# A change to a kernel

A Trainium2 kernel in raw Bass. Each change is traced through the code before it is run; then its result is given, and at the end why.

## The inputs

From the reference program:

~~~python
kernel_name = 'mk_adj_preln_d4_adj_128_d39bb3'
~~~

The reference program's inputs, by name, type and shape:

~~~text
x: float32 [8192, 128]
adj: float32 [8192, 8192]
L0_gnn_t: float32 [1]
L0_gnn_alpha: float32 [1]
L0_gnn_W: float32 [128, 128]
L0_gnn_b: float32 [128]
L1_gnn_W: float32 [128, 128]
L2_gnn_W: float32 [128, 128]
L2_gnn_b: float32 [128]
L3_gnn_W: float32 [128, 128]
L3_gnn_b: float32 [128]
~~~

## The kernel

This version passes the check below. Parts that the changes do not touch are left out, as marked.

~~~python
import concourse.bass as bass
from concourse import mybir
from contextlib import ExitStack
P = 128
TPG = 4
GROUP = TPG * P
PIECE = 512
SLOTS = 4
TOPK = 32
PREFIX = 64
NEAR = 4
HALFK = 16
ROUNDS_ALL = TOPK // 8
LIST = 1 + 2 * HALFK
# ... lines 15 to 19 left out
NAT = 4
CT = 4
SGG = 2
LN_EPS = 1e-5
# ... lines 24 to 29 left out
AX = mybir.AxisListType
RMAX = bass.bass_isa.ReduceOp.max
FAR_BELOW = -3.0e38
class Steps:
    def __init__(self, engine, semaphore, carrier):
        self.engine, self.semaphore, self.carrier = engine, semaphore, carrier
        self.base, self.turn, self.per, self.k = 0, None, 0, 0
    def value(self, k):
        return self.base + k if self.turn is None else self.turn * self.per + (self.base + k)
    def mark(self, instruction):
        instruction.then_inc(self.semaphore, 1)
        self.k += 1
        return self.k
    def settle(self, k=None, tell=None):
        self.engine.wait_ge(self.semaphore, self.value(self.k if k is None else k))
        if tell is not None:
            self.engine.sem_inc(tell, 1)
        elif self.turn is not None:
            self.engine.sem_inc(self.carrier, 1)
    def link(self, instruction, tell=None):
        self.mark(instruction)
        self.settle(tell=tell)
    def enter(self, turn, per):
        self.base, self.turn, self.per, self.k = self.base + self.k, turn, per, 0
    def leave(self, turns):
        assert self.k == self.per, (self.k, self.per)
        self.base, self.turn, self.k = self.base + turns * self.per, None, 0
def build(nc, x, adj, alpha, w0, b0, w1, w2, b2, w3, b3, out):
    N = x.shape[0]
    NT = N // P
    NG = NT // TPG
    NPC = N // PIECE
    BPP = PIECE // P
    NP = NT // 2
    K4 = NPC // SLOTS
    NSG = NG // SGG
    TSG = TPG * SGG
    SGW = GROUP * SGG
    CHUNKS = NT // CT
    ROW = P + 1
# ... lines 70 to 76 stand in the diff
    KROWS = 2
    NEAR_STEPS = (2, 5, 8, 11, 13, 15)
    GBS = 6
    assert NPC % SLOTS == 0 and CT == BPP and NSG == 8 and NEAR * PIECE == 2 * SGW and sum(NEAR_IN + NEAR_AFTER) == NT
    x_v = x.rearrange("(t p) f -> p t f", p=P)
    out_v = out.rearrange("(t p) f -> p t f", p=P)
    adj_v = adj.rearrange("(g r p) (c x) -> g c p r x", p=P, r=TPG, x=PIECE)
    adj_rows = adj.rearrange("(t p) n -> t p n", p=P)
    HEAD = PREFIX + 1
# ... lines 86 to 92 left out
    with ctx:
        def sb(name, shape, dt=fp32):
# ... lines 95 to 99 left out
        X = sb("X", [P, NT, P])
        HB = sb("HB", [P, NT, ROW])
        H = HB[:, :, 0:P]
        GR = sb("GR", [P, NT, ROW])
        G = GR[:, :, 0:P]
        AGG = H
        D = sb("D", [P, 9 * 1024])
        PIECES = sb("PIECES", [P, max(SLOTS * TPG * PIECE, N)])
        ATS = sb("ATS", [P, NAT, 2 * GROUP])
        AT = [ATS[:, i, :] for i in range(NAT)]
        HT = sb("HT", [P, 2, GROUP])
        agg4 = sb("agg4", [P, TPG, P])
        wnat = agg4[:, 0:2, :]
        iota = sb("iota", [P, PIECE])
        e4 = sb("e4", [P, 2, TPG])
        junk_rows = sb("junk_rows", [P, P])
        ident = sb("ident", [P, P])
        W = [sb(f"W{i}", [P, P]) for i in range(4)]
        bias = sb("bias", [P, 3, P])
        alph = sb("alph", [P, 2])
        IDX = sb("IDX", [P, NT, LIST], u16)
        idx_now = [sb(f"idx_now{i}", [P, 1 + HALFK], u32) for i in range(2)]
        OWNM = sb("OWNM", [P, NT])
        own4 = sb("own4", [P, TPG])
        RS = sb("RS", [P, NT])
        DEN = sb("DEN", [P, NT])
        FLAGS = sb("FLAGS", [P, 3, NT])
        CTL = sb("CTL", [1, 4, NT], i32)
        sm = sb("sm", [P, 14, NT])
# ... lines 129 to 132 left out
        s4 = sb("s4", [P, 10, TPG])
# ... lines 134 to 136 left out
        nothing = sb("nothing", [P, 1 + HALFK])
# ... lines 138 to 141 left out
        eps_col = sb("eps_col", [P, 1])
        pieces = [PIECES[:, i * TPG * PIECE:(i + 1) * TPG * PIECE].rearrange("p (r x) -> p r x", r=TPG)
# ... lines 144 to 162 left out
        CW = NPC * 8
        at = [0]
        def part(n):
            at[0] += n
# ... lines 167 to 173 stand in the diff
        zcum = part(TPG * PREFIX).rearrange("p (r k) -> p r k", r=TPG)
        ones = part(PREFIX)
        top = part(TPG * TOPK).rearrange("p (r k) -> p r k", r=TPG)
        topm = part(TPG * TOPK).rearrange("p (r k) -> p r k", r=TPG)
        topd = part(TPG * TOPK).rearrange("p (r k) -> p r k", r=TPG)
        KEY = [part(TPG * PIECE).rearrange("p (r x) -> p r x", r=TPG) for _ in range(NKEY)]
        psT = [pb(f"psT{i}", [P, 2 * GROUP]) for i in range(2)]
        psU = pb("psU", [P, 2 * GROUP])
        psA, psN = psU[:, 0:GROUP], psU[:, GROUP:2 * GROUP]
# ... lines 183 to 188 stand in the diff
            return (psA, psN)[h][:, 0:2 * ROW].rearrange("p (r f) -> p r f", f=ROW)
        junk_tile = junk_rows[:, :]
        banks = [[psT[i][:, 0:GROUP], psT[i][:, GROUP:2 * GROUP], (psA, psN)[i]] for i in range(2)]
        def acc(i, r):
# ... lines 193 to 208 left out
        pick_step = sem("pick_step")
        act_step = sem("act_step")
        piece_loaded = [sem(f"piece_loaded{i}") for i in range(SLOTS)]
# ... lines 212 to 229 left out
        from_act = sem("from_act")
# ... lines 231 to 244 left out
        pj_taken = sem("pj_taken")
# ... lines 246 to 276 left out
        HALF = [slice(0, NT // 2), slice(NT // 2, NT)]
        UNITS = NG
        STORED = 16 * (PAIRS // NAT)
        def pause(count):
            for _ in range(count):
                yield
# ... lines 283 to 288 stand in the diff
            return 16 * (NG * K4 + q // SLOTS + 1)
        @block.sync
        def _(sp):
            sp.dma_start(X[:, :, :], x_v).then_inc(s_load, 16)
            sp.dma_start(wnat[:, 0, :], w0).then_inc(s_load, 16)
            sp.dma_start(wnat[:, 1, :], w2).then_inc(s_load, 16)
            sp.dma_start(W[1][:, :], w1).then_inc(s_load, 16)
            sp.dma_start(W[3][:, :], w3).then_inc(s_load, 16)
            for n, b in enumerate((b0, b2, b3)):
                sp.dma_start(bias[:, n, :], b.partition_broadcast(P)).then_inc(s_load, 16)
            sp.dma_start(alph[:, 0:1], alpha.partition_broadcast(P)).then_inc(s_load, 16)
# ... lines 300 to 306 left out
                        sp.sem_inc(carrier["sp"], 1)
# ... lines 308 to 312 left out
            def store_pairs(n):
                for K in (2 * n, 2 * n + 1):
                    sp.wait_ge(pair_copied, K + 1)
                    sp.dma_start(turned[K // NP, K % NP, :, :], AT[K % NAT]).then_inc(pair_stored[K % NAT], 16)
            for n in range(NPIECES):
                if n >= SLOTS:
                    store_pairs(n - SLOTS)
                    sp.wait_ge(pair_transposed, 2 * (n - SLOTS + 1))
                    sp.wait_ge(masked, 2 * (n - SLOTS + 1))
                    if (n - SLOTS) % NPC == 0:
                        sp.wait_ge(scanned, 2 * (n - SLOTS) + 1)
                sp.dma_start(pieces[n % SLOTS], adj_v[n // NPC, n % NPC, :, :, :]).then_inc(piece_loaded[n % SLOTS], 16)
# ... lines 325 to 335 left out
                        sp.sem_inc(carrier["sp"], 1)
                        sp.dma_start(ring[0][:, 0, :], base_v[bass.ds(t, 1), :, :]).then_inc(extra_loaded, 16)
                        sp.wait_ge(extra_reduced, t + 1)
                        sp.sem_inc(carrier["sp"], 1)
                        sp.dma_start(base_v[bass.ds(t, 1), :, :], GB[:, 0, :]).then_inc(extra_stored, 16)
                        sp.wait_ge(extra_stored, t * 16 + 16)
                        sp.sem_inc(carrier["sp"], 1)
# ... lines 343 to 359 left out
            for k in range(2):
                sp.wait_ge(x_done, k + 1)
                sp.dma_start(out_v[:, HALF[k], :], X[:, HALF[k], :]).then_inc(s_out, 16)
            sp.wait_ge(s_out, 32)
        @block.gpsimd
        def _(pool):
            pool.memset(ident[:, :], 0.0).then_inc(s_ident, 1)
            pool.wait_ge(s_ident, 1)
            pool.affine_select(out=ident[:, :], in_=ident[:, :], compare_op=ALU.not_equal, fill=1.0,
                               base=0, pattern=[[-1, P]], channel_multiplier=1).then_inc(ident_ready, 1)
            pool.iota(own4[:, :], [[P, TPG]], base=1, channel_multiplier=1,
                      allow_small_or_imprecise_dtypes=True).then_inc(ident_ready, 1)
            pool.iota(iota[:, :], [[1, PIECE]], base=1, channel_multiplier=0,
                      allow_small_or_imprecise_dtypes=True).then_inc(ident_ready, 1)
            pool.memset(nothing[:, :], float(PREFIX)).then_inc(extra_constants, 1)
            pool.memset(IDXG[:, :, :], PREFIX).then_inc(extra_constants, 1)
            pool.wait_ge(extra_constants, 2)
# ... lines 377 to 383 stand in the diff
                    key = KEY[n % NKEY][:, r, :]
                    if r % KROWS == 0:
                        pool.wait_ge(masked, 2 * n + r // KROWS + 1)
                    pool.tensor_tensor(key, key, iota[:, :], ALU.mult).then_inc(keyed, 1)
            pool.wait_ge(flags_ready, 1)
            pool.partition_all_reduce(FLAGR[:, :, :].rearrange("p a t -> p (a t)"),
                                      FLAGS[:, :, :].rearrange("p a t -> p (a t)"), P, RMAX)\
# ... lines 391 to 440 left out
        def _(pe):
# ... lines 442 to 444 left out
            nc.tensor.transpose(psX[:, P:2 * P], wnat[:, 1, :], ident[:, :]).then_inc(weights_transposed, 1)
            def project(n, w):
                with pe.Fori(0, NG // 2) as i:
                    for h in range(2):
                        pe.wait_ge(staged, i * 2 + (n * NG + h + 1))
                        for r in range(TPG):
                            last = nc.tensor.transpose(psT[h][:, r * P:(r + 1) * P],
                                                       AT[h][:, r * P:(r + 1) * P], ident[:, :])
                        last.then_inc(stage_read, 1)
                    for h, ps in enumerate((psX, psY)):
                        pe.wait_ge(hT_copied, i * 2 + (n * NG + h + 1))
                        pe.wait_ge(proj_out, i * 2 + (n * NG + h + 1))
                        for r in range(TPG):
                            last = nc.tensor.matmul(ps[:, r * P:(r + 1) * P],
                                                    AT[h][:, GROUP + r * P:GROUP + (r + 1) * P], W[w][:, :],
                                                    start=True, stop=True)
                        last.then_inc(projected, 1)
            def turn_pair(K):
                n, h = K // 2, K % 2
                if h == 0:
                    pe.wait_ge(piece_loaded[n % SLOTS], 16 * (n // SLOTS + 1))
                if K >= 2:
                    pe.wait_ge(pair_copied, K - 1)
                for b in range(2):
                    x0 = h * 2 * P + b * P
                    for r in range(TPG):
                        last = nc.tensor.transpose(psT[h][:, b * GROUP + r * P:b * GROUP + (r + 1) * P],
                                                   pieces[n % SLOTS][:, r, x0:x0 + P], ident[:, :])
                last.then_inc(pair_transposed, 1)
            def add_pair(K):
                g, k = K // NP, K % NP
                pe.wait_ge(pair_copied, K + 1)
                if g and k == 0:
                    pe.wait_ge(agg_copied, g)
                for b in range(2):
                    j = 2 * k + b
                    for r in range(TPG):
                        last = nc.tensor.matmul(sum4(r), AT[K % NAT][:, b * GROUP + r * P:b * GROUP + (r + 1) * P],
                                                HB[:, j, :], start=(j == 0 and r % 2 == 0),
                                                stop=(j == NT - 1 and r % 2 == 1))
# ... lines 485 to 501 stand in the diff
                turn_pair(0)
                pe.wait_ge(pass_ready, 1)
                for K in range(PAIRS):
                    if K + 1 < PAIRS:
                        turn_pair(K + 1)
                    add_pair(K)
# ... lines 508 to 517 stand in the diff
                for r in range(TPG):
                    last = nc.tensor.transpose(psX[:, r * P:(r + 1) * P], AGG[:, u * TPG + r, :], ident[:, :])
                last.then_inc(pj_turned, 1)
            def project_h2(u):
                pe.wait_ge(pj_copied, UNITS + u + 1)
                pe.wait_ge(pj_taken, UNITS + u)
                if u == SGG:
                    pe.wait_ge(prefix_ready, 1)
                for r in range(TPG):
                    last = nc.tensor.matmul(psY[:, r * P:(r + 1) * P], HT[:, u % 2, r * P:(r + 1) * P], W[2][:, :],
                                            start=True, stop=True)
                last.then_inc(pj_out, 1)
            def turn_prefix():
                pe.wait_ge(pj_taken, UNITS + 1)
# ... lines 532 to 534 left out
            def turn_prefix_back():
                pe.wait_ge(pj_taken, UNITS + SGG)
                pe.wait_ge(prefix_scanned, 1)
                nc.tensor.transpose(psY[0:PREFIX, P:2 * P], pfx[:, 1, :], ident[:, :]).then_inc(prefix_n, 1)
            def turned_pass():
                pe.wait_ge(pair_copied, PAIRS)
                pe.wait_ge(agg_copied, NG)
                for s in range(NSG):
                    for k in range(NP):
                        q = s * NP + k
                        pe.wait_ge(piece_loaded[q % SLOTS], loaded(q))
# ... lines 546 to 551 left out
                        for b in range(2):
                            j = 2 * k + b
                            for r in range(TSG):
                                last = nc.tensor.matmul(acc(s % 2, r), wide[q % SLOTS][:, b, r * P:(r + 1) * P],
                                                        GR[:, j, :], start=(j == 0 and opens(r)),
                                                        stop=(j == NT - 1 and closes(r)))
                        last.then_inc(piece_multiplied, 1)
                        if s == 0:
                            first, end = PREPS[-1]
                            for u in range(first, end):
# ... lines 562 to 568 stand in the diff
                                if k == k0 + 2 * (u % 2):
                                    turn_h2(u)
                                if k == k0 + 1 + 2 * (u % 2):
                                    project_h2(u)
# ... lines 573 to 579 left out
            def chunk_products():
                for c in range(CHUNKS):
                    pe.wait_ge(tiles_made, (c + 1) * CT)
                    for s in range(NSG):
# ... lines 584 to 586 left out
                        for kk in range(2):
                            q = PIECES_L1 + 2 * m + kk
                            pe.wait_ge(piece_loaded[q % SLOTS], loaded(q))
                            for b in range(2):
# ... lines 591 to 595 left out
                                for r in range(TSG):
                                    last = nc.tensor.matmul(acc(m % 2, r), wide[q % SLOTS][:, b, r * P:(r + 1) * P],
                                                            Hc[c % 2][:, jj, :], start=(jj == 0 and opens(r)),
                                                            stop=(jj == CT - 1 and closes(r)))
                            last.then_inc(piece_multiplied, 1)
            def project_out():
                for u in range(NG):
                    pe.wait_ge(out_scaled, u // (NG // 2) + 1)
# ... lines 604 to 624 left out
        def _(act):
# ... lines 626 to 630 left out
            def job(out, in_, func, **kw):
                wait_job()
                nc.scalar.activation(out, in_, func, **kw).then_inc(from_act, 1)
            def project(n):
                with act.Fori(0, NG // 2) as i:
                    for h in range(2):
                        act.wait_ge(stage_read, i * 2 + (n * NG + h + 1 + 2))
                        act.wait_ge(projected, i * 2 + (n * NG + h + 1))
# ... lines 639 to 641 left out
            def copy_pair(K):
                act.wait_ge(pair_transposed, K + 1)
                if K >= NAT:
                    act.wait_ge(pair_used, K - NAT + 1)
                    act.wait_ge(pair_stored[K % NAT], 16 * (K // NAT))
                nc.scalar.activation(AT[K % NAT], psT[K % 2][:, :], ACT.Copy).then_inc(pair_copied, 1)
            def mask(K):
                n, rows = K // 2, slice(K % 2 * KROWS, (K % 2 + 1) * KROWS)
                act.wait_ge(piece_loaded[n % SLOTS], 16 * (n // SLOTS + 1))
                if n >= NKEY:
                    act.wait_ge(scanned, K - 2 * NKEY + 1)
                nc.scalar.activation(KEY[n % NKEY][:, rows, :], pieces[n % SLOTS][:, rows, :], ACT.Sign)\
                    .then_inc(masked, 1)
            def copy_sums(g):
# ... lines 656 to 658 left out
                for h in range(2):
                    t = g * TPG + 2 * h
                    nc.scalar.activation(RS[:, t:t + 2], sum4_rows(h)[:, :, P], ACT.Copy)
                    last = nc.scalar.activation(agg4[:, 2 * h:2 * h + 2, :], sum4_rows(h)[:, :, 0:P], ACT.Copy,
# ... lines 663 to 672 stand in the diff
                for t in tiles:
                    square(0, t)
                    if t % 2:
# ... lines 676 to 682 stand in the diff
                    square(2, t)
                    if t % TPG == TPG - 1:
                        u = t // TPG
                        act.wait_ge(pj_turned, u + 1)
# ... lines 687 to 692 stand in the diff
                wait_job()
                for t in tiles:
                    square(3, t)
                    if t % 2:
# ... lines 697 to 707 stand in the diff
                    g, k = K // NP, K % NP
                    copy_pair(K)
                    mask(K)
                    if g and k == 0:
                        copy_sums(g - 1)
                        for first, end in PREPS:
                            if end == g:
# ... lines 715 to 727 left out
            def take_sums(s):
                act.wait_ge(piece_multiplied, SLOTS + (s + 1) * NP)
                for r in range(TSG):
                    t = s * TSG + r
                    st.mark(nc.scalar.activation(junk_tile, acc(s % 2, r)[:, 0:P], ACT.Square,
                                                 accum_out=sm[:, 2, t:t + 1]))
                    st.settle()
                for n, (first, end) in enumerate(SPANS):
                    ts = slice(s * TSG + first, s * TSG + end)
                    nc.scalar.activation(DEN[:, ts], acc_rows(s % 2, n)[:, :, P], ACT.Copy)
                    last = nc.scalar.activation(AGG[:, ts, :], acc_rows(s % 2, n)[:, :, 0:P], ACT.Copy)
                last.then_inc(sg_copied, 1)
            def l1_rows(s):
                first, end = s, s + 1
# ... lines 742 to 873 left out
        def _(dve):
# ... lines 875 to 878 left out
            def S(k, ts=slice(0, NT)):
                return sm[:, k, ts]
            def tell_act(n=1):
                asked[0] += n
                dve.sem_inc(for_act, n)
            def answered():
                dve.wait_ge(from_act, asked[0])
# ... lines 886 to 888 left out
            def by_row(a, n=NT):
                return a.unsqueeze(2).to_broadcast([P, n, P])
# ... lines 891 to 910 left out
            def artanh_asks(y, ts=slice(0, NT)):
                a, q = S(12, ts), S(11, ts)
                link(v.tensor_scalar(q, y, -1.0, 1.0, ALU.mult, ALU.add))
                link(v.reciprocal(q, q))
                link(v.scalar_tensor_tensor(a, y, 1.0, q, ALU.add, ALU.mult))
                tell_act()
            def artanh_ends(out, y, ts=slice(0, NT)):
                q, y2, m = S(11, ts), S(10, ts), S(9, ts)
                link(v.tensor_tensor(y2, y, y, ALU.mult))
                link(v.tensor_scalar(q, y2, 1.0 / 13, None, ALU.mult))
                for k in (11, 9, 7, 5, 3):
                    link(v.scalar_tensor_tensor(q, q, 1.0 / k, y2, ALU.add, ALU.mult))
                link(v.scalar_tensor_tensor(q, q, 1.0, y, ALU.add, ALU.mult))
                link(v.tensor_scalar(m, y, 0.25, None, ALU.is_lt))
                answered()
                link(v.scalar_tensor_tensor(q, S(13, ts), -0.5, q, ALU.mult, ALU.add))
                link(v.tensor_tensor(q, q, m, ALU.mult))
                link(v.scalar_tensor_tensor(out, S(13, ts), 0.5, q, ALU.mult, ALU.add))
# ... lines 929 to 931 left out
            def project(n, src, dest):
                def stage(i, h):
                    dve.wait_ge(stage_read, i * 2 + (n * NG + h + 1))
                    dve.sem_inc(carrier["dve"], 1)
                    v.tensor_copy(AT[h][:, 0:GROUP], tiles_of(src, i * 2 + h)).then_inc(staged, 1)
                def take(i, h, g):
                    dve.wait_ge(projected, i * 2 + (n * NG + h + 1 + 2))
                    dve.sem_inc(carrier["dve"], 1)
                    ps = (psX, psY)[h][:, :].rearrange("p (r f) -> p r f", f=P)
                    v.tensor_copy(g, ps).then_inc(proj_out, 1)
                for h in range(2):
                    stage(0, h)
                with dve.Fori(0, NG // 2 - 1) as i:
                    for h in range(2):
                        stage(i + 1, h)
                    for h in range(2):
                        take(i, h, tiles_of(dest, i * 2 + h))
# ... lines 949 to 978 stand in the diff
                pk.settle()
                yield
# ... lines 981 to 991 stand in the diff
                        for r in range(TPG):
                            pk.mark(v.max(top[:, r, to + rd * 8:to + rd * 8 + 8], keys[:, r, part_of]))
                        pk.settle()
                        yield
                        if rd + 1 < HALFK // 8:
                            for r in range(TPG):
                                pk.mark(v.match_replace(keys[:, r, part_of], top[:, r, to + rd * 8:to + rd * 8 + 8],
# ... lines 999 to 1050 stand in the diff
                     tell=x_updated)
# ... lines 1052 to 1059 stand in the diff
                link(v.tensor_scalar(T(0), T(0), -1.0 / P, None, ALU.mult))
                link(v.tensor_tensor(G[:, ts, :], X[:, ts, :], by_row(T(0), n), ALU.add))
                tell_act()
                yield from pause(n // 2 + 5)
                answered()
                link(v.tensor_scalar(T(0), T(0), 1.0 / P, LN_EPS, ALU.mult, ALU.add))
                tell_act()
                yield from pause(5)
                answered()
                link(v.reciprocal(T(1), T(1)))
                link(v.scalar_tensor_tensor(G[:, ts, :], G[:, ts, :], 0.0, by_row(T(1), n), ALU.max, ALU.mult),
# ... lines 1071 to 1112 stand in the diff
                for n in range(NPIECES):
                    g, c = n // NPC, n % NPC
                    if c == 0:
                        if g:
                            for _ in picks:
# ... lines 1118 to 1120 left out
                            for first, end in PREPS:
                                if end == g:
                                    for _ in prep:
                                        pass
# ... lines 1125 to 1131 stand in the diff
                        for r in range(h * KROWS, (h + 1) * KROWS):
                            last = v.max(cand[g % 2][:, r, c, :], KEY[n % NKEY][:, r, :])
                        last.then_inc(scanned, 1)
                    for _ in range(2):
# ... lines 1136 to 1150 left out
            def general_form():
                STEPS = 3 * ROUNDS_ALL + 5
                any_general = dve.value_load(CTL[0:1, 3, 0:1], min_val=0, max_val=1)
                with dve.If(any_general > 0):
                    ge = Steps(dve, general_step, carrier["dve"])
                    with dve.Fori(0, NT) as t:
# ... lines 1157 to 1159 left out
                        with dve.If(general > 0):
                            ge.enter(t, STEPS)
                            row = D[:, 0:N]
# ... lines 1163 to 1235 left out
            def l1_rows(s):
# ... lines 1237 to 1239 left out
                def T(k):
                    return S(k, ts)
# ... lines 1242 to 1311 left out
                for u in range(2 * first, 2 * end):
                    dve.wait_ge(pj_out, UNITS + u + 1)
                    v.tensor_tensor(AGG[:, u * TPG:(u + 1) * TPG, :], psY[:, :].rearrange("p (r f) -> p r f", f=P),
                                    group_bias(1), ALU.add).then_inc(pj_taken, 1)
                if first == 0:
                    dve.wait_ge(prefix_copied, 1)
                    link(v.tensor_tensor_scan(pfx[:, 1, :], pfx[:, 0, :], pfx[:, 0, :], FAR_BELOW, ALU.max, ALU.max),
                         tell=prefix_scanned)
# ... lines 1320 to 1331 left out
            def add_sums(c, s):
                m = c * NSG + s
                dve.wait_ge(piece_multiplied, SLOTS + PIECES_L1 + 2 * (m + 1))
                if c:
                    dve.wait_ge(sums_added, m - NSG + 1)
                for n, (first, end) in enumerate(SPANS):
                    sums = GR[:, s * TSG + first:s * TSG + end, :]
                    if c == 0:
                        last = v.tensor_copy(sums, acc_rows(m % 2, n))
                    else:
                        last = v.tensor_tensor(sums, acc_rows(m % 2, n), sums, ALU.add)
                last.then_inc(sums_added, 1)
            pk = Steps(dve, pick_step, carrier["dve"])
            dve.sem_inc(row_used, 1)
            link(v.memset(eps_col[:, :], LN_EPS))
            link(v.memset(HB[:, :, P], 1.0))
            dve.wait_ge(s_load, LOADS)
            dve.wait_ge(ident_ready, 3)
            dve.wait_ge(extra_constants, 3)
            link(v.tensor_scalar(alph[:, 1:2], alph[:, 0:1], -1.0, 1.0, ALU.mult, ALU.add))
            layernorm()
# ... lines 1353 to 1358 stand in the diff
            link(v.tensor_scalar(ctlf[:, 2, :], FLAGR[0:1, 2, :], 0.0, None, ALU.is_gt))
            link(v.tensor_scalar(ctlf[:, 3, :], ctlf[:, 2, :], float(HALFK), None, ALU.mult))
            for k in range(2):
                link(v.tensor_tensor(ctlf[:, k, :], FLAGR[0:1, k, :], ctlf[:, 3, :], ALU.max))
                link(v.tensor_scalar(CTL[:, k, :], ctlf[:, k, :], 1.0, float(HALFK), ALU.max, ALU.min))
            link(v.tensor_copy(CTL[:, 2, :], ctlf[:, 2, :]))
            link(v.tensor_reduce(CTL[:, 3, 0:1], ctlf[:, 2, :], AX.X, ALU.max), tell=ctl_ready)
# ... lines 1366 to 1442 left out
~~~

## The check

Each version is built for the chip and then run in the instruction-level simulator with its race detector on. The run must end, and the outputs must be finite and agree with the reference within bounds. A version can fail by a data race, a semaphore race, a deadlock, NaN or inf, wrong values, a read of memory that it has not written, or a refusal by the build. The simulator fills memory that was never written with NaN and refuses most reads of bytes that still belong to an earlier tile. The race detector takes semaphore waits and drains, with what follows from them, as order. Queue order serves between TensorE's matmuls and transposes, except in the row-tile case below; on another engine it does not order a compute instruction's write after an earlier compute instruction's read, whatever the distance. It also counts as data races, when nothing orders them, two engines on one PSUM bank and 32-partition quadrant, reads included; two matmuls from different row tiles of one tiling mode into one bank and quadrant; and two Pool instructions in which different Q7 cores both read or both write the same 16 partitions, the cores being counted from each operand's start partition. A wait on an engine's compute instruction covers its earlier compute instructions. Most reads of SBUF or PSUM bytes last written under another tensor's name are refused, padding included.

## Change 1, to the kernel above

~~~diff
--- before.py
+++ after.py
@@ -70,7 +70,8 @@
     SPANS = [(0, 3), (3, 6), (6, 8)]
     NEAR_IN = [0, 0, 6, 6, 6, 6, 6, 2]
     NEAR_AFTER = [0, 4, 6, 6, 6, 6, 4, 0]
-    PREPS = [(0, 4), (4, 7), (7, 10), (10, 13), (13, 16)]
+    PREPS = [(0, 3), (3, 6), (6, 9), (9, 12), (12, 16)]
+    UNIT_GAP = 10
     PAIRS = NG * NP
     NPIECES = NG * NPC
     NKEY = 3
@@ -167,7 +168,7 @@
             assert at[0] <= D.shape[1]
             return D[:, at[0] - n:at[0]]
         cand = [part(TPG * CW).rearrange("p (r c e) -> p r c e", r=TPG, e=8) for _ in range(2)]
-        cbase = part(NPC)
+        cbase = part(TPG * NPC)
         pos = part(TPG * CW).rearrange("p (r c e) -> p r c e", r=TPG, e=8)
         keys = part(TPG * CW).rearrange("p (r k) -> p r k", r=TPG)
         zero = part(TPG * PREFIX).rearrange("p (r k) -> p r k", r=TPG)
@@ -183,6 +184,16 @@
         psX = pb("psX", [P, GROUP])
         psY = pb("psY", [P, GROUP])
         halves = [psN, psA]
+        scratch = [0]
+        def narrow(n):
+            scratch[0] += n
+            assert scratch[0] <= psY.shape[1]
+            return psY[:, scratch[0] - n:scratch[0]]
+        s4p = narrow(10 * TPG).rearrange("p (k r) -> p k r", r=TPG)
+        e4p = narrow(2 * TPG).rearrange("p (k r) -> p k r", r=TPG)
+        basep = narrow(TPG * NPC)
+        ownp = narrow(TPG)
+        smp = narrow(14 * 12).rearrange("p (k t) -> p k t", t=12)
         def sum4(r):
             return (psA, psN)[r // 2][:, (r % 2) * ROW:(r % 2 + 1) * ROW]
         def sum4_rows(h):
@@ -283,6 +294,8 @@
         FULL_A = 16 * (1 + HALFK)
         FULL_B = 16 * HALFK
         PIECES_L1 = NSG * NP
+        def prep_rows(first, end):
+            return sm[:, :, first * TPG:end * TPG] if end == NG else smp[:, :, 0:(end - first) * TPG]
         def tiles_of(A, g):
             return A[:, bass.ds(g * TPG, TPG)]
         def loaded(q):
@@ -377,7 +390,7 @@
             pool.memset(pfxn[PREFIX:HEAD, :], FAR_BELOW).then_inc(extra_constants, 1)
             pool.wait_ge(pass_ready, 1)
             pool.memset(ones, 1.0).then_inc(pick_constants, 1)
-            pool.iota(cbase, [[PIECE, NPC]], base=0, channel_multiplier=0,
+            pool.iota(cbase, [[0, TPG], [PIECE, NPC]], base=0, channel_multiplier=0,
                       allow_small_or_imprecise_dtypes=True).then_inc(pick_constants, 1)
             for n in range(NPIECES):
                 for r in range(TPG):
@@ -485,17 +498,19 @@
                 last.then_inc(pair_used, 1)
             def turn_h1(u, b):
                 pe.wait_ge(h1_ready, b + 1)
-                if u:
+                if u and b < len(PREPS) - 1:
+                    pe.wait_ge(pj_taken, u)
+                elif u:
                     pe.wait_ge(pj_copied, u)
                 for r in range(TPG):
                     last = nc.tensor.transpose(psX[:, r * P:(r + 1) * P], G[:, u * TPG + r, :], ident[:, :])
                 last.then_inc(pj_turned, 1)
-            def project_h1(u):
+            def project_h1(u, b):
                 pe.wait_ge(pj_copied, u + 1)
                 if u:
                     pe.wait_ge(pj_taken, u)
                 for r in range(TPG):
-                    last = nc.tensor.matmul(psY[:, r * P:(r + 1) * P], HT[:, u % 2, r * P:(r + 1) * P], W[1][:, :],
+                    last = nc.tensor.matmul((psX if b < len(PREPS) - 1 else psY)[:, r * P:(r + 1) * P], HT[:, u % 2, r * P:(r + 1) * P], W[1][:, :],
                                             start=True, stop=True)
                 last.then_inc(pj_out, 1)
             def adjacency_pass():
@@ -508,10 +523,10 @@
                     for b, (first, end) in enumerate(PREPS[:-1]):
                         turned_from = end * NP + 20 + 2 * (end - first)
                         for u in range(first, end):
-                            if K == turned_from + 4 * (u - first):
+                            if K == turned_from + UNIT_GAP * (u - first):
                                 turn_h1(u, b)
-                            if K == turned_from + 4 * (u - first) + 6:
-                                project_h1(u)
+                            if K == turned_from + UNIT_GAP * (u - first) + 5:
+                                project_h1(u, b)
             def turn_h2(u):
                 pe.wait_ge(h2_ready, u + 1)
                 pe.wait_ge(pj_copied, UNITS + u)
@@ -562,7 +577,7 @@
                                 if k == 9 + 2 * (u - first):
                                     turn_h1(u, len(PREPS) - 1)
                                 if k == 10 + 2 * (u - first):
-                                    project_h1(u)
+                                    project_h1(u, len(PREPS) - 1)
                         if s:
                             k0 = 20 if s <= 2 else 24
                             for u in range(2 * (s - 1), 2 * s):
@@ -663,10 +678,11 @@
                                                 scale=alph[:, 0:1])
                 last.then_inc(agg_copied, 1)
             def prepare(first, end):
-                ts = slice(first * TPG, end * TPG)
                 tiles = range(first * TPG, end * TPG)
+                rows = prep_rows(first, end)
                 def square(row, t):
-                    st.mark(nc.scalar.activation(junk_tile, G[:, t, :], ACT.Square, accum_out=sm[:, row, t:t + 1]))
+                    k = t - first * TPG
+                    st.mark(nc.scalar.activation(junk_tile, G[:, t, :], ACT.Square, accum_out=rows[:, row, k:k + 1]))
                     st.settle()
                 yield from pause(10)
                 wait_job()
@@ -676,7 +692,7 @@
                         yield
                 st.settle(tell=from_act)
                 yield from pause(5)
-                job(sm[:, 1, ts], sm[:, 0, ts], ACT.Sqrt)
+                job(rows[:, 1, :], rows[:, 0, :], ACT.Sqrt)
                 yield from pause(5)
                 wait_job()
                 for t in tiles:
@@ -687,6 +703,8 @@
                         if u >= 2:
                             act.wait_ge(pj_out, u - 1)
                         nc.scalar.activation(HT[:, u % 2, :], psX[:, :], ACT.Copy).then_inc(pj_copied, 1)
+                        if end < NG:
+                            yield from pause(UNIT_GAP - TPG)
                     yield
                 st.settle(tell=from_act)
                 yield from pause(8)
@@ -697,11 +715,11 @@
                         yield
                 st.settle(tell=from_act)
                 yield from pause(6)
-                job(sm[:, 2:4, ts], sm[:, 2:4, ts], ACT.Sqrt)
+                job(rows[:, 2:4, :], rows[:, 2:4, :], ACT.Sqrt)
                 yield from pause(6)
-                job(sm[:, 13, ts], sm[:, 12, ts], ACT.Ln)
+                job(sm[:, 13, first * TPG:end * TPG], rows[:, 12, :], ACT.Ln)
                 yield from pause(8)
-                job(sm[:, 5, ts], sm[:, 5, ts], ACT.Tanh)
+                job(rows[:, 5, :], rows[:, 5, :], ACT.Tanh)
             def adjacency_pass():
                 prep = iter(())
                 for K in range(PAIRS):
@@ -949,30 +967,34 @@
                 for h in range(2):
                     take(NG // 2 - 1, h, dest[:, (NG - 2 + h) * TPG:(NG - 1 + h) * TPG, :])
                 dve.wait_ge(proj_out, (n + 1) * NG + 2)
+            def small_of(g):
+                return s4p if g < NG - 1 else s4
             def pick(g):
                 found = cand[g % 2]
+                sp = small_of(g)
                 cf, pf = [a.rearrange("p r c e -> p (r c e)") for a in (found, pos)]
-                base = cbase.unsqueeze(2).to_broadcast([P, NPC, 8])
+                base = basep if g < NG - 1 else cbase
                 kf = keys.rearrange("p r k -> p (r k)")
                 posk = pos.rearrange("p r c e -> p r (c e)")
                 near, far = slice(0, NEAR * 8), slice(NEAR * 8, CW)
                 lists = ((near, 0), (far, HALFK))
                 for r in range(TPG):
                     pk.mark(v.tensor_tensor_scan(zcum[:, r, :], ones, zero[:, r, :], 0.0, ALU.mult, ALU.add))
-                pk.mark(v.tensor_scalar(s4[:, 5, :], s4[:, 6, :], 0.0, None, ALU.is_lt))
+                pk.mark(v.tensor_scalar(sp[:, 5, :], sp[:, 6, :], 0.0, None, ALU.is_lt))
                 pk.settle()
                 yield
-                for r in range(TPG):
-                    pk.mark(v.tensor_tensor(keys[:, r, :].rearrange("p (c e) -> p c e", e=8), found[:, r, :, :], base,
-                                            ALU.add))
+                pk.mark(v.tensor_tensor(kf.rearrange("p (k e) -> p k e", e=8), cf.rearrange("p (k e) -> p k e", e=8),
+                                        base.unsqueeze(2).to_broadcast([P, TPG * NPC, 8]), ALU.add))
+                pk.mark(v.tensor_scalar(own4[:, :], ownp if g < NG - 1 else own4[:, :],
+                                        float(g * GROUP) if g < NG - 1 else float(GROUP), None, ALU.add))
                 pk.mark(v.tensor_scalar(pf, cf, 0.0, None, ALU.is_gt))
                 pk.settle()
                 yield
-                pk.mark(v.tensor_reduce(s4[:, 0, :], found[:, :, :, 7], AX.X, ALU.max))
+                pk.mark(v.tensor_reduce(sp[:, 0, :], found[:, :, :, 7], AX.X, ALU.max))
                 pk.mark(v.tensor_tensor(kf, kf, pf, ALU.mult))
                 pk.settle()
                 yield
-                pk.mark(v.tensor_reduce(s4[:, 1, :], posk, AX.X, ALU.add))
+                pk.mark(v.tensor_reduce(sp[:, 1, :], posk, AX.X, ALU.add))
                 for r in range(2):
                     pk.mark(v.scalar_tensor_tensor(keys[:, r, :], keys[:, r, :], own4[:, r:r + 1], keys[:, r, :],
                                                    ALU.not_equal, ALU.mult))
@@ -981,11 +1003,10 @@
                 for r in range(2, TPG):
                     pk.mark(v.scalar_tensor_tensor(keys[:, r, :], keys[:, r, :], own4[:, r:r + 1], keys[:, r, :],
                                                    ALU.not_equal, ALU.mult))
-                pk.mark(v.tensor_scalar(s4[:, 2, :], s4[:, 1, :], -1.0, float(TOPK), ALU.mult, ALU.add))
+                pk.mark(v.tensor_scalar(sp[:, 2, :], sp[:, 1, :], -1.0, float(TOPK), ALU.mult, ALU.add))
                 pk.settle()
                 yield
                 pk.mark(v.tensor_scalar(pf, kf, 0.0, None, ALU.is_gt))
-                pk.mark(v.tensor_scalar(own4[:, :], own4[:, :], float(GROUP), None, ALU.add))
                 pk.settle()
                 for rd in range(HALFK // 8):
                     for part_of, to in lists:
@@ -999,52 +1020,52 @@
                                                         keys[:, r, part_of], 0.0))
                             pk.settle()
                             yield
-                pk.mark(v.tensor_reduce(s4[:, 7, :], posk[:, :, near], AX.X, ALU.add))
-                pk.mark(v.tensor_reduce(s4[:, 8, :], posk[:, :, far], AX.X, ALU.add))
+                pk.mark(v.tensor_reduce(tiles_of(FLAGS[:, 0, :], g), posk[:, :, near], AX.X, ALU.add))
+                pk.mark(v.tensor_reduce(sp[:, 8, :], posk[:, :, far], AX.X, ALU.add))
                 pk.settle()
                 yield
-                pk.mark(v.tensor_tensor(zcum, zcum, s4[:, 2, :].unsqueeze(2).to_broadcast([P, TPG, PREFIX]), ALU.is_lt))
+                pk.mark(v.tensor_tensor(zcum, zcum, sp[:, 2, :].unsqueeze(2).to_broadcast([P, TPG, PREFIX]), ALU.is_lt))
                 pk.mark(v.tensor_scalar(topm, top, 0.0, None, ALU.is_gt))
-                pk.mark(v.tensor_scalar(s4[:, 4, :], s4[:, 0, :], 0.0, None, ALU.is_gt))
+                pk.mark(v.tensor_scalar(s4[:, 4, :], sp[:, 0, :], 0.0, None, ALU.is_gt))
                 pk.settle()
                 yield
-                pk.mark(v.tensor_reduce(s4[:, 3, :], zcum, AX.X, ALU.add))
-                pk.mark(v.scalar_tensor_tensor(s4[:, 4, :], s4[:, 1, :], float(TOPK) - 0.5, s4[:, 4, :], ALU.is_gt, ALU.max))
-                pk.mark(v.tensor_tensor(s4[:, 9, :], s4[:, 7, :], s4[:, 8, :], ALU.max))
+                pk.mark(v.tensor_reduce(sp[:, 3, :], zcum, AX.X, ALU.add))
+                pk.mark(v.scalar_tensor_tensor(s4[:, 4, :], sp[:, 1, :], float(TOPK) - 0.5, s4[:, 4, :], ALU.is_gt, ALU.max))
+                pk.mark(v.tensor_tensor(s4[:, 9, :], tiles_of(FLAGS[:, 0, :], g), sp[:, 8, :], ALU.max))
                 pk.settle()
                 yield
-                pk.mark(v.scalar_tensor_tensor(s4[:, 5, :], s4[:, 9, :], HALFK + 0.5, s4[:, 5, :], ALU.is_gt, ALU.max))
-                pk.mark(v.tensor_copy(tiles_of(FLAGS[:, 0, :], g), s4[:, 7, :]))
-                pk.mark(v.tensor_copy(tiles_of(FLAGS[:, 1, :], g), s4[:, 8, :]))
+                pk.mark(v.scalar_tensor_tensor(sp[:, 5, :], s4[:, 9, :], HALFK + 0.5, sp[:, 5, :], ALU.is_gt, ALU.max))
+                pk.mark(v.tensor_copy(tiles_of(FLAGS[:, 1, :], g), sp[:, 8, :]))
                 pk.settle()
                 yield
-                pk.mark(v.tensor_tensor(tiles_of(FLAGS[:, 2, :], g), s4[:, 4, :], s4[:, 5, :], ALU.max))
-                pk.mark(v.tensor_tensor(s4[:, 7, :], s4[:, 1, :], s4[:, 7, :], ALU.subtract))
-                slot0 = s4[:, 3, :].unsqueeze(2).to_broadcast([P, TPG, TOPK])
+                pk.mark(v.tensor_tensor(tiles_of(FLAGS[:, 2, :], g), s4[:, 4, :], sp[:, 5, :], ALU.max))
+                pk.mark(v.tensor_tensor(s4[:, 7, :], sp[:, 1, :], tiles_of(FLAGS[:, 0, :], g), ALU.subtract))
+                slot0 = sp[:, 3, :].unsqueeze(2).to_broadcast([P, TPG, TOPK])
                 pk.mark(v.scalar_tensor_tensor(topd, top, float(PREFIX), slot0, ALU.add, ALU.subtract))
                 pk.settle()
                 yield
-                pk.mark(v.tensor_tensor(s4[:, 7, :], s4[:, 7, :], s4[:, 8, :], ALU.subtract))
+                pk.mark(v.tensor_tensor(sp[:, 7, :], s4[:, 7, :], sp[:, 8, :], ALU.subtract))
                 pk.mark(v.tensor_tensor(topd, topd, topm, ALU.mult))
                 pk.settle()
                 yield
-                pk.mark(v.tensor_scalar(tiles_of(OWNM, g), s4[:, 7, :], -1.0, -FAR_BELOW, ALU.add, ALU.mult))
+                pk.mark(v.tensor_scalar(tiles_of(OWNM, g), sp[:, 7, :], -1.0, -FAR_BELOW, ALU.add, ALU.mult))
                 pk.mark(v.tensor_tensor(tiles_of(IDX[:, :, 1:LIST], g), topd, slot0, ALU.add))
-                pk.mark(v.tensor_copy(tiles_of(IDX[:, :, 0], g), s4[:, 3, :]))
+                pk.mark(v.tensor_copy(tiles_of(IDX[:, :, 0], g), sp[:, 3, :]))
                 pk.settle()
             def update(g):
                 ts = slice(g * TPG, (g + 1) * TPG)
                 yield from pause(2)
                 dve.wait_ge(agg_copied, g + 1)
-                link(v.tensor_scalar(e4[:, 0, :], RS[:, ts], alph[:, 0:1], alph[:, 1:2], ALU.mult, ALU.add))
-                link(v.tensor_scalar(e4[:, 1, :], e4[:, 0, :], 0.0, None, ALU.is_equal))
-                link(v.tensor_tensor(e4[:, 0, :], e4[:, 0, :], e4[:, 1, :], ALU.add))
-                link(v.reciprocal(e4[:, 0, :], e4[:, 0, :]))
-                link(v.tensor_scalar(e4[:, 1, :], e4[:, 1, :], -1.0, 1.0, ALU.mult, ALU.add))
-                link(v.tensor_tensor(e4[:, 0, :], e4[:, 0, :], e4[:, 1, :], ALU.mult))
+                link(v.tensor_scalar(e4p[:, 0, :], RS[:, ts], alph[:, 0:1], alph[:, 1:2], ALU.mult, ALU.add))
+                mark(v.tensor_scalar(e4[:, 0, :], e4p[:, 0, :], 0.0, None, ALU.is_equal))
+                mark(v.tensor_scalar(e4[:, 1, :], e4p[:, 0, :], 0.0, None, ALU.not_equal))
+                settle()
+                link(v.tensor_tensor(e4p[:, 0, :], e4p[:, 0, :], e4[:, 0, :], ALU.add))
+                link(v.reciprocal(e4p[:, 0, :], e4p[:, 0, :]))
+                link(v.tensor_tensor(e4p[:, 0, :], e4p[:, 0, :], e4[:, 1, :], ALU.mult))
                 link(v.scalar_tensor_tensor(agg4[:, :, :], H[:, ts, :], alph[:, 1:2], agg4[:, :, :], ALU.mult, ALU.add))
                 yield
-                link(v.tensor_tensor(agg4[:, :, :], agg4[:, :, :], by_row(e4[:, 0, :], TPG), ALU.mult))
+                link(v.tensor_tensor(agg4[:, :, :], agg4[:, :, :], by_row(e4p[:, 0, :], TPG), ALU.mult))
                 link(v.tensor_tensor(agg4[:, :, :], agg4[:, :, :], group_bias(0), ALU.add))
                 yield
                 link(v.scalar_tensor_tensor(X[:, ts, :], agg4[:, :, :], 0.0, X[:, ts, :], ALU.max, ALU.add),
@@ -1052,8 +1073,11 @@
             def prepare(first, end):
                 ts = slice(first * TPG, end * TPG)
                 n = (end - first) * TPG
+                rows = prep_rows(first, end)
                 def T(k):
-                    return S(k, ts)
+                    return rows[:, k, :]
+                def U(k):
+                    return sm[:, k, ts]
                 yield from pause(5)
                 link(v.tensor_reduce(T(0), X[:, ts, :], AX.X, ALU.add))
                 yield
@@ -1071,42 +1095,59 @@
                      tell=h1_ready)
                 tell_act()
                 yield from pause(8)
+                ps = psY if end == NG else psX
                 for u in range(first, end):
                     dve.wait_ge(pj_out, u + 1)
-                    v.tensor_copy(G[:, u * TPG:(u + 1) * TPG, :], psY[:, :].rearrange("p (r f) -> p r f", f=P))\
+                    v.tensor_copy(G[:, u * TPG:(u + 1) * TPG, :], ps[:, :].rearrange("p (r f) -> p r f", f=P))\
                         .then_inc(pj_taken, 1)
-                    yield from pause(4)
+                    yield from pause(UNIT_GAP if u + 1 < end else 4)
                 answered()
                 dve.wait_ge(pj_taken, end)
                 tell_act()
                 yield from pause(n // 2 + 6)
                 answered()
-                link(v.tensor_scalar(T(4), T(3), 0.0, None, ALU.add))
-                link(v.tensor_scalar(sm[:, 2:4, ts], sm[:, 2:4, ts], 1e-30, None, ALU.max))
+                link(v.tensor_scalar(U(4), T(3), 0.0, None, ALU.add))
+                link(v.tensor_scalar(rows[:, 2:4, :], rows[:, 2:4, :], 1e-30, None, ALU.max))
                 tell_act()
                 yield from pause(6)
                 answered()
-                link(v.tensor_scalar(T(5), T(2), 1.0 - 1e-5, None, ALU.min))
-                artanh_asks(T(5), ts)
+                y, ys, q, y2, m = T(5), U(1), T(11), U(10), U(9)
+                link(v.tensor_scalar(y, T(2), 1.0 - 1e-5, None, ALU.min))
+                mark(v.tensor_scalar(U(0), y, -1.0, 1.0, ALU.mult, ALU.add))
+                mark(v.tensor_scalar(ys, y, 0.0, None, ALU.add))
+                settle()
+                link(v.reciprocal(U(0), U(0)))
+                link(v.scalar_tensor_tensor(T(12), y, 1.0, U(0), ALU.add, ALU.mult))
+                tell_act()
                 yield from pause(6)
-                artanh_ends(T(6), T(5), ts)
-                yield
-                link(v.reciprocal(T(7), T(2)))
-                link(v.tensor_tensor(T(5), T(3), T(7), ALU.mult))
-                link(v.tensor_tensor(T(5), T(5), T(6), ALU.mult))
+                link(v.tensor_tensor(y2, y, ys, ALU.mult))
+                link(v.tensor_scalar(q, y2, 1.0 / 13, None, ALU.mult))
+                for k in (11, 9, 7, 5, 3):
+                    link(v.scalar_tensor_tensor(q, q, 1.0 / k, y2, ALU.add, ALU.mult))
+                link(v.scalar_tensor_tensor(q, q, 1.0, ys, ALU.add, ALU.mult))
+                link(v.tensor_scalar(m, y, 0.25, None, ALU.is_lt))
+                answered()
+                link(v.scalar_tensor_tensor(q, U(13), -0.5, q, ALU.mult, ALU.add))
+                link(v.tensor_tensor(q, q, m, ALU.mult))
+                link(v.scalar_tensor_tensor(U(6), U(13), 0.5, q, ALU.mult, ALU.add))
+                yield
+                link(v.reciprocal(U(8), T(2)))
+                link(v.tensor_tensor(T(5), T(3), U(8), ALU.mult))
+                link(v.tensor_tensor(T(5), T(5), U(6), ALU.mult))
                 tell_act()
                 yield from pause(7)
                 answered()
-                link(v.reciprocal(T(7), T(3)))
-                link(v.tensor_tensor(T(7), T(7), T(5), ALU.mult))
-                link(v.tensor_tensor(T(6), T(7), T(7), ALU.mult))
-                link(v.tensor_tensor(T(6), T(6), T(4), ALU.mult))
+                link(v.reciprocal(U(8), T(3)))
+                link(v.tensor_tensor(T(7), T(5), U(8), ALU.mult))
+                link(v.tensor_scalar(U(8), T(7), 0.0, None, ALU.add))
+                link(v.tensor_tensor(T(6), T(7), U(8), ALU.mult))
+                link(v.tensor_tensor(T(6), T(6), U(4), ALU.mult))
                 link(v.tensor_scalar(T(6), T(6), -1.0, 1.0, ALU.mult, ALU.add))
                 link(v.tensor_scalar(T(6), T(6), 1e-5, None, ALU.max))
                 yield
                 link(v.reciprocal(T(6), T(6)))
                 link(v.tensor_scalar(GR[:, ts, P], T(6), 2.0, -1.0, ALU.mult, ALU.add))
-                link(v.scalar_tensor_tensor(T(7), T(6), 2.0, T(7), ALU.mult, ALU.mult))
+                link(v.scalar_tensor_tensor(T(7), T(6), 2.0, U(8), ALU.mult, ALU.mult))
                 link(v.tensor_tensor(G[:, ts, :], G[:, ts, :], by_row(T(7), n), ALU.mult), tell=g_ready)
             def adjacency_pass():
                 picks, sums, prep = iter(()), iter(()), iter(())
@@ -1125,7 +1166,7 @@
                                     prep = prepare(first, end)
                         dve.wait_ge(piece_loaded[n % SLOTS], 16 * (n // SLOTS + 1))
                         pk.mark(v.tensor_scalar(zero, pieces[n % SLOTS][:, :, 0:PREFIX], 0.0, None, ALU.is_equal))
-                        pk.mark(v.tensor_reduce(s4[:, 6, :], pieces[n % SLOTS][:, :, 0:PREFIX], AX.X, ALU.min))
+                        pk.mark(v.tensor_reduce(small_of(g)[:, 6, :], pieces[n % SLOTS][:, :, 0:PREFIX], AX.X, ALU.min))
                         pk.settle()
                     for h in range(2):
                         dve.wait_ge(keyed, n * TPG + (h + 1) * KROWS)
@@ -1353,6 +1394,8 @@
             project(0, H, H)
             dve.sem_inc(pass_ready, 1)
             dve.wait_ge(pick_constants, 2)
+            link(v.tensor_copy(basep, cbase))
+            link(v.tensor_copy(ownp, own4[:, :]))
             adjacency_pass()
             dve.sem_inc(flags_ready, 1)
             dve.wait_ge(flags_reduced, 1)
~~~

### Trace

1. The diff, in order.
   - PREPS becomes four batches of 3 groups and one of 4, and UNIT_GAP = 10 is new.
   - `cbase` in D grows from NPC to TPG*NPC columns.
   - `narrow` carves `s4p`, `e4p`, `basep`, `ownp` and `smp` out of PSUM tensor `psY`.
   - `prep_rows` chooses `smp`, or `sm` for the last batch.
   - The Pool `iota` fills the wider `cbase`.
   - PE: `turn_h1` waits on pj_taken for early batches, and `project_h1` writes `psX` for early batches. The K offsets change.
   - ACT `prepare`: the `accum_out`, Sqrt, Ln and Tanh operands become `rows`, with a pause after each HT copy.
   - DVE `pick`: small columns move to `sp`, the base comes from `basep`, and own4 is computed before its use.
   - DVE `update`: partly on `e4p`.
   - DVE `prepare`: T on `rows`, U on `sm`, with the artanh written out.
   - The prefix minimum goes to `small_of(g)[:, 6, :]`. `basep` and `ownp` are copied before the pass.

2. Sizes. `NSG == 8` and SGG = 2 give NG = 16, NT = 64, N = 8192, NPC = 16, NP = 32, PAIRS = 512 and CW = 128. D holds 9216 columns.
   - Parts: cand 1024, cbase 64, pos 512, keys 512, zero 256, zcum 256, ones 64, top/topm/topd 384. These sum to 3072.
   - KEY is 3*2048 = 6144, so the total is exactly 9216. `assert at[0] <= D.shape[1]` holds with nothing spare.
   - `psY` scratch: 40 + 8 + 64 + 4 + 168 = 284 of 512 columns, so its assert holds too. All 284 columns lie in one 2 KiB bank and on all four quadrants.
   - `smp` has 12 tile columns, and an early batch has 3*4 = 12.

3. Does any VectorE instruction now take two PSUM tensor inputs, of which the Trainium skill's PSUM page says the second reads as zeros?
   - In `pick`, the key add takes cf (SBUF) and `basep` (PSUM). `sp[5]` takes s4[9] and sp[5]. s4[7] takes sp[1] and FLAGS. sp[7] takes s4[7] and sp[8].
   - In `update`, e4p[0] pairs with e4[0] or e4[1].
   - In `prepare`, y2 = y (PSUM) * ys (SBUF), and the q chain pairs q with y2 or ys. T(12) pairs y with U(0), T(5) pairs T(3) with U(8), T(6) pairs T(7) with U(8), and the last T(7) pairs T(6) with U(8).
   - Each has one PSUM input. All are fp32, so the write-dtype rule holds. GpSimd touches only `cbase` and `own4`, both SBUF. Closed.

4. Initialisation and values. `link(v.tensor_copy(basep, cbase))` follows `dve.wait_ge(pick_constants, 2)`, and `own4` was covered by `ident_ready, 3`.
   - For g = 0, own4 = ownp + 0. For g = 7 it is ownp + 3584. For g = 14 it is ownp + 7168. For g = 15 it is own4 + 512, which is ownp + 7680. These equal the former values.
   - The add settles one stage before `own4[:, r:r + 1]` is read.

5. Does PE overwrite the scratch in `psY` during the pass? Batches b = 0..3 use `(psX if b < len(PREPS) - 1 else psY)`, and `turn_h1` writes only psX. The first project_h1 into psY is for the last batch, in `turned_pass`.
   - `project(0, H, H)` used psY before the pass. Its `take` of the last half waits on `projected`, and the DVE waits on `proj_out` before `basep` is written. PE is clear of psY in the pass.

6. psX reuse. PE transposes unit u into psX, and ACT copies it out (`pj_copied`). `project_h1(u)` waits `pj_copied >= u + 1` and overwrites psX, then DVE copies it (`pj_taken`). The next turn waits `pj_taken >= u`.
   - For u = 1 in batch 0, the turn waits for one take. For u = 3, `h1_ready >= 2` and `pj_taken >= 3` hold it. Each handoff of psX is ordered.

7. Schedule of batch 0. `turned_from` = 3*32 + 20 + 6 = 122, so turns are at K = 122, 132 and 142, and projections at 127, 137 and 147.
   - ACT's yields before the second squares are 10 + 6 + 5 + 5 = 26. The tile that ends unit 0 comes 3 yields later, and units are then 6 + 4 = 10 yields apart.
   - If the generator advances once per K (that line is left out), the HT copies fall at about K = 125, 135 and 145, between turn and projection. Batch 3's last projection is at K = 384 + 51 = 435, below 512. No cycle appears in the printed lines.

8. Which engines use the psY bank during the pass? The DVE does, through `pick`: `sp[:, 5, :]`, `base = basep`, `sp[:, 0, :]`, `sp[:, 1, :]` and so on. So does the prefix minimum in `small_of(g)[:, 6, :]`, and so does `e4p` in `update`.
   - ACT does as well: `accum_out=rows[:, row, k:k + 1]` with `rows = smp`, then `job(rows[:, 1, :], rows[:, 0, :], ACT.Sqrt)`, the Ln read of `rows[:, 12, :]`, and the Tanh.
   - The question is whether every ACT access is ordered against every DVE access.

9. DVE's `prepare(0, 3)` writes G, runs `tell_act()`, then `yield from pause(n // 2 + 5)`, 11 yields for n = 12, before `answered()`. The yields exist so that picks and scans run meanwhile.
   - ACT passes `wait_job()` and issues 12 `square(0, t)` into `smp`, two per yield. Its `for_act` wait orders it only after DVE work up to the tell, not after DVE work that follows.
   - DVE joins ACT's results only at `answered()`, after those 11 yields.

10. Do the piece semaphores supply the missing order? `mask(K)` on ACT waits `scanned, K - 2 * NKEY + 1`. At K = 108 that is 103, so by that wait DVE is known only up to the first half of piece 51.
    - DVE at piece n waits `keyed`, which follows `masked` up to 2n + 2. That covers ACT instructions issued before mask(2n + 1).
    - Hence a square issued after mask(108) is unordered with DVE work placed after the scans of pieces 52 and 53, where ACT has been observed only up to masks 105 and 107. The squares of K = 108 are not covered by DVE until `keyed` of piece 54.
    - Between those points the DVE issues group-3 pick stages, since picks are consumed in the loop after the scans. Stages such as the key add on `basep` and the `sp[:, 0, :]` and `sp[:, 1, :]` reductions touch psY.

11. Could the left-out lines keep picks away from every ACT access? The pick generator has many stages for each group. Group boundaries also carry `small_of(g)[:, 6, :]` for every g < 15, and each `update` runs a chain on `e4p`. ACT's squares, Sqrt, squares again, Sqrt, Ln and Tanh spread over dozens of K per batch, in four batches. The deliberate pauses overlap the two streams, and none of the printed waits separates them bank by bank.
    - The columns are disjoint (`s4p` 0..39, `smp` 116..283), but the PSUM page says that any two different engines on one bank and quadrant collide, even at disjoint columns and with reads against reads. The check counts exactly that.

12. Before the change, ACT wrote `sm` and DVE used `s4`, both SBUF tensors at disjoint bytes, so the overlap was harmless. Moving both into the one bank of `psY` turns it into a conflict.

13. Weighing. Space, PSUM operand counts, first writes, own4 values and the psX handoffs close. The fault met first is in batch 0: ACT's `accum_out` into `smp` against DVE's `pick` accesses to `s4p`/`basep`, with nothing between them on one bank and quadrant. It depends on missing order rather than on timing luck, so the race detector is expected to report a PSUM bank conflict.

Verdict before the run: it fails with a data race (chance of passing: 6 in 100).

### Result

The version failed with a data race.

~~~text
PsumBankConflict: PSUM bank conflict (core 0): DVE WRITE(psY) and the earlier Activation WRITE(psY) both use PSUM bank 7, partitions 0-31, and nothing orders them: the earlier instruction is Activation instruction #256 and engine DVE is only synchronized with Activation instructions through #251.
Prior Instruction I-24969 : ACT Activation out=[dt.float32@junk_rows_set:[[128, 128], [1, 128]], dt.float32@psY_set+120:[[512, 128], [1, 1]]] in=[dt.float32@GR_set+516:[[8256, 128], [1, 128]], 0, 1, 0] func=ActivationFunctionType.Square  update:S[act_step]++1
Current Instruction I-31784 : DVE TensorReduce out=[dt.float32@psY_set+32:[[512, 128], [1, 4]]] in=[dt.float32@D_set+1120:[[9216, 128], [128, 4], [1, 96]]] op=AluOpType.add axis=AxisListType.X  update:S[pick_step]++1
Prior Instruction Traceback:
  File 
~~~

## Trying a fix

Steps 8 to 13 found it. Activation #256 writes `smp` at psY+120; the TensorReduce writes `sp[:, 8, :]` at psY+32. DVE is synchronized only through #251. Every ACT-touched row, Sqrt, Ln and Tanh included, must leave psY; rows 6, 7 and 11, used by DVE alone, may stay.

~~~diff
--- before.py
+++ after.py
@@ -296,5 +296,5 @@
         PIECES_L1 = NSG * NP
         def prep_rows(first, end):
-            return sm[:, :, first * TPG:end * TPG] if end == NG else smp[:, :, 0:(end - first) * TPG]
+            return sm[:, :, first * TPG:end * TPG]
         def tiles_of(A, g):
             return A[:, bass.ds(g * TPG, TPG)]
@@ -1076,5 +1076,5 @@
                 rows = prep_rows(first, end)
                 def T(k):
-                    return rows[:, k, :]
+                    return smp[:, k, 0:n] if end < NG and k in (6, 7, 11) else rows[:, k, :]
                 def U(k):
                     return sm[:, k, ts]
~~~

ACT then has no printed access to psY during the pass, so DVE keeps the bank alone. T and U now share `sm` rows in early batches, as they already did in the last one, and each shared row is dead before reuse. No instruction gains a second PSUM input, and the sizes stand. The remaining risk is a hidden deadlock in the new psX schedule, or a left-out line that uses psY or row 8 of `sm`. Chance of passing: 82 in 100.

The patched version passed the check.

The run confirms that the printed cause stood and that the psX schedule ends without deadlock in the simulator; nothing was run on a chip. The patch cures the fault: ACT no longer writes or reads `smp`. "must leave psY" is too strong, since waits between the two engines would serve too. Given up is PSUM placement for early-batch rows 0 to 3, 5 and 12.

## Why change 1 failed

The deciding rule is in the check and the Trainium skill's PSUM page: two engines on one bank and quadrant collide even at disjoint columns. A chip would be harmed when the accesses overlap in time: error 1004, a ScalarE or VectorE write that collides with another write is mostly dropped, and a colliding read mostly gets wrong data.

The trace in hindsight. Steps 8 to 10 decided it, apart from the errors named below, and step 13 names the reported pair of engines, with `accum_out` first.

Step 9 is false in "DVE joins ACT's results only at `answered()`": the `keyed` waits also cover ACT's earlier instructions, as step 10 says.

Step 10 is false in "group-3 pick stages". `pick` reads all 16 pieces of `cand[g % 2]`, and at pieces 52 and 53 group 3 is incomplete, so the stages are group 2's. Its examples, the key add and the `sp[:, 0, :]` and `sp[:, 1, :]` reductions, are stages 2 to 4 of `pick`, while the reported reduction is in stage 12. At the two stages per piece that `for _ in range(2)` suggests, stage 12 falls at piece 53 and the examples at pieces 48 and 49. Its masks hold: piece 53 gives `masked` 108, i.e. mask(107), which is likely the last ACT instruction that DVE had observed.

Step 3 is false in "GpSimd touches only `cbase` and `own4`". Pool also handles `ident`, `iota`, `KEY` and others. The operand of its own that the change widens is `cbase`.

Step 1 is too broad: the pause after an HT copy comes only in early batches, and the Ln still writes `sm`. Step 4 is false in "one stage before": the `own4` add settles in stage 2 of `pick`, and `own4` is first read in stage 4. Step 6 is false in "The next turn waits" for the last batch, whose turns wait on `pj_copied` and `h1_ready` instead.

Steps 7 and 10 rested on the left-out lines that advance the generators. The sums 9216 and 284 recount correctly. The failing run did not settle the psX handoffs of step 6; the patched version keeps them and passed.

To carry over. When data moves from SBUF into a PSUM bank, list every engine that touches that bank and find what orders, through waits or drains, every two accesses of different engines to one quadrant of it, reads included, since disjoint columns that were safe in SBUF can collide there.
